# A change to a kernel

A Trainium2 kernel in raw Bass. Each change is traced through the code before it is run; then its result is given, and at the end why.

## The inputs

From the reference program:

~~~python
kernel_name = 'mk_conv_preact_d2_conv_nchw1024_r2_9e8e17'
~~~

The reference program's inputs, by name, type and shape:

~~~text
x: float32 [16, 512, 32, 32]
L0_conv_W: float32 [8, 64, 576]
L0_conv_b: float32 [8, 64]
L1_conv_conv1_w: float32 [128, 512]
L1_conv_conv1_b: float32 [128]
L1_conv_bn1_g: float32 [128]
L1_conv_bn1_b: float32 [128]
L1_conv_bn1_m: float32 [128]
L1_conv_bn1_v: float32 [128]
L1_conv_off_w: float32 [18, 128, 3, 3]
L1_conv_off_b: float32 [18]
L1_conv_dconv_w: float32 [128, 128, 3, 3]
L1_conv_dconv_b: float32 [128]
L1_conv_bn2_g: float32 [128]
L1_conv_bn2_b: float32 [128]
L1_conv_bn2_m: float32 [128]
L1_conv_bn2_v: float32 [128]
L1_conv_conv2_w: float32 [512, 128]
L1_conv_conv2_b: float32 [512]
L1_conv_bn3_g: float32 [512]
L1_conv_bn3_b: float32 [512]
L1_conv_bn3_m: float32 [512]
L1_conv_bn3_v: float32 [512]
~~~

## The kernel

This version passes the check below.

~~~python
import concourse.bass as bass
from concourse import mybir
from contextlib import ExitStack
def build_program(nc, x, w_group, b_group, w_in, w_off, b_off, w_def, w_out, bn, eye, fold, blocks, offset_fold,
                  grid, tables, out):
    f32, f16, i32, u32 = mybir.dt.float32, mybir.dt.float16, mybir.dt.int32, mybir.dt.uint32
    ALU = mybir.AluOpType
    ACT = mybir.ActivationFunctionType
    IMAGES, CHANNELS, HEIGHT, WIDTH = 16, 512, 32, 32
    PIX = HEIGHT * WIDTH
    HALF = PIX // 2
    HROWS = HEIGHT // 2
    QUADS = CHANNELS // 128
    GROUPS = 8
    GIN = CHANNELS // GROUPS
    TAPS = 9
    PITCH = WIDTH + 2
    PLANE = PITCH * (HEIGHT + 2)
    TILES = 9
    ROWS = TILES * 128
    HPLANE = PITCH * (HEIGHT + 3)
    NDX = ROWS + PITCH
    CH = 128
    OFFS = 2 * TAPS
    CHUNKS = 2 * TAPS
    SLOTS = CHUNKS
    SHIFT = 7
    RING = 3
    TBUFS = 3
    PER = 4
    ROW = 4 * CH
    COLS = PIX // GIN
    XBUFS = 4
    EPS = 1e-5
    ctx = ExitStack()
    with ctx:
        def sb(name, shape, dt):
            return ctx.enter_context(nc.sbuf_tensor("sb_" + name, shape, dt))
        def sem(name):
            return ctx.enter_context(nc.semaphore(name))
        xs = sb("xs", [128, XBUFS, QUADS, PIX], f32)
        split1 = sb("split1", [128, GROUPS, PLANE], f16)
        wg = sb("wg", [128, GROUPS, TAPS, 2 * GIN], f16)
        conv_sb = sb("conv_sb", [128, 3, PIX], f32)
        norm1 = sb("norm1", [128, PIX], f32)
        diff = sb("diff", [128, NDX + 2 * ROWS], f32)
        h_sb = sb("h_sb", [128, HPLANE], f32)
        h_split = sb("h_split", [128, 2, HPLANE], f16)
        table_sb = sb("table_sb", [128, TBUFS, ROW], f32)
        rows = sb("rows", [128, RING * PER, ROW], f32)
        val = sb("val", [128, 2, PER * CH], f32)
        valT = sb("valT", [128, 2, HALF], f32)
        w1 = sb("w1", [128, QUADS * CH], f32)
        w1_norm = sb("w1_norm", [128, QUADS * CH], f32)
        wo = sb("wo", [128, TAPS, 64], f16)
        wd = sb("wd", [128, TAPS * CH], f32)
        w2 = sb("w2", [128, QUADS * 128], f32)
        mid = sb("mid", [128, HALF], f32)
        res = sb("res", [128, QUADS, HALF], f32)
        eye_sb = sb("eye_sb", [128, 128], f32)
        blocks_sb = sb("blocks_sb", [128, 128], f32)
        fold_sb = sb("fold_sb", [128, GIN], f32)
        ofold_sb = sb("ofold_sb", [128, 2 * OFFS], f32)
        grid_sb = sb("grid_sb", [128, 8 * OFFS], f32)
        bias0 = sb("bias0", [128, GROUPS], f32)
        bias_off = sb("bias_off", [128, 1], f32)
        eps_sb = sb("eps_sb", [128, 1], f32)
        bn_sb = sb("bn_sb", [128, 6, 5], f32)
        bn_s = sb("bn_s", [128, 6], f32)
        bn_t = sb("bn_t", [128, 6], f32)
        bn_tmp = sb("bn_tmp", [128, 6], f32)
        raw2 = sb("raw2", [128, 2, 6], f32)
        sums1 = sb("sums1", [128, 2, QUADS], f32)
        mv2 = sb("mv2", [128, QUADS, 2], f32)
        gs1 = sb("gs1", [128, 6, QUADS], f32)
        gs2 = sb("gs2", [128, 6, QUADS], f32)
        h_bias = sb("h_bias", [128, 1], f32)
        pos = sb("pos", [128, 8 * OFFS], f32)
        posi = sb("posi", [128, 8 * OFFS], i32)
        posf = sb("posf", [128, 8 * OFFS], f32)
        posg = sb("posg", [128, 8 * OFFS], f32)
        frac = sb("frac", [128, 2, 8, TAPS, 2], f32)
        ridx = sb("ridx", [128, 2, 8, TAPS], i32)
        dx, dy, dxy = diff[:, 0:NDX], diff[:, NDX:NDX + ROWS], diff[:, NDX + ROWS:NDX + 2 * ROWS]
        offs_sb = w1_norm
        raw_wg = rows[:, :, :].rearrange("p a b -> p (a b)")[:, 0:GROUPS * TAPS * GIN]
        raw_wo = diff[:, 0:TAPS * OFFS]
        banks = [ctx.enter_context(nc.psum_tensor(f"bank{n}", [128, 512], f32)) for n in range(8)]
        pair_ps = banks[0:2]
        shuf_ps = banks[2]
        small_ps = banks[3]
        stat1_ps = small_ps[:, 0:2 * QUADS]
        stat2_ps = small_ps[:, 2 * QUADS:4 * QUADS]
        shift_ps = small_ps[:, 32:33]
        offT_ps = small_ps[:, 64:64 + 8 * OFFS]
        valT_ps = banks[4:6]
        def_ps = banks[6]
        out_ps = banks[7]
        weights_in = sem("weights_in")
        consts_in = sem("consts_in")
        pool_passed = sem("pool_passed")
        dve_passed = sem("dve_passed")
        zeroed = sem("zeroed")
        w_high = sem("w_high")
        w_low = sem("w_low")
        bn_chain = sem("bn_chain")
        bn_sqrt = sem("bn_sqrt")
        x_loaded = [[sem(f"x_loaded{p}{q}") for q in range(QUADS)] for p in (0, 1)]
        sums_done = sem("sums_done")
        mean1_done = sem("mean1_done")
        read1_done = sem("read1_done")
        chain1 = sem("chain1")
        var1_done = sem("var1_done")
        root1_done = sem("root1_done")
        scale1_done = sem("scale1_done")
        norm1_done = sem("norm1_done")
        low1_done = sem("low1_done")
        stats2_done = sem("stats2_done")
        agg2_chain = sem("agg2_chain")
        mean2_done = sem("mean2_done")
        read2_done = sem("read2_done")
        square2 = sem("square2")
        recip2 = sem("recip2")
        var2_done = sem("var2_done")
        root2_done = sem("root2_done")
        scale2_done = sem("scale2_done")
        w1_done = sem("w1_done")
        shift_done = sem("shift_done")
        bias_done = sem("bias_done")
        conv_done = sem("conv_done")
        conv_out = sem("conv_out")
        shuf_done = sem("shuf_done")
        mid_done = sem("mid_done")
        in_done = sem("in_done")
        h_done = sem("h_done")
        h_high = sem("h_high")
        h_low = sem("h_low")
        diff_done = sem("diff_done")
        tile_done = sem("tile_done")
        tile_out = sem("tile_out")
        tile_stored = [sem(f"tile_stored{n}") for n in range(TBUFS)]
        off_done = sem("off_done")
        off_out = sem("off_out")
        offT_done = sem("offT_done")
        pos_chain = sem("pos_chain")
        pos_done = sem("pos_done")
        gathered = [sem(f"gathered{n}") for n in range(RING)]
        lerp_y = sem("lerp_y")
        val_done = sem("val_done")
        valT_done = sem("valT_done")
        val_out = sem("val_out")
        def_done = sem("def_done")
        d_out = sem("d_out")
        out_done = sem("out_done")
        relu_done = sem("relu_done")
        sum_done = sem("sum_done")
        stored = [sem(f"stored{n}") for n in range(QUADS)]
        N_CONSTS = 12
        def count(per, image, n):
            total = image * per + n
            return max(total, 0) if isinstance(image, int) else total
        def run(eng, step):
            for t in (-2, -1, 0, 1):
                step(t, t % XBUFS, t >= 1, t >= 0, t >= -1, True)
            with eng.Fori(0, (IMAGES - 4) // XBUFS) as j:
                for k in range(2, 2 + XBUFS):
                    step(XBUFS * j + k, k % XBUFS, True, True, True, True)
            step(IMAGES - 2, (IMAGES - 2) % XBUFS, True, True, True, False)
            step(IMAGES - 1, (IMAGES - 1) % XBUFS, True, True, False, False)
            step(IMAGES, IMAGES % XBUFS, True, False, False, False)
        CONV_FIRST = {3: (3, 0), 4: (3, 1), 5: (4, 1), 6: (5, 0), 7: (5, 1), 8: (6, 1), 9: (7, 0), 10: (7, 1),
                      12: (0, 1), 13: (1, 1)}
        CONV_THEN = {4: (4, 0), 7: (6, 0), 11: (0, 0), 12: (1, 0), 16: (2, 0), 17: (2, 1)}
        NEXT_CONV = 11
        OUT_LATE = (6, 9)
        SHUFFLE = {5: (1, 0), 6: (1, 1), 8: (2, 0), 9: (2, 1), 10: (3, 0), 11: (3, 1), 15: (0, 0), 16: (0, 1)}
        NEXT_SHUFFLE = 12
        STATS = {2: 0, 7: 1, 10: 2, 12: 3}
        PARTS2 = (slice(0, 3), slice(3, 4))
        MEAN2, VAR2, ROOT2, SCALE2 = (11, 13), (11, 13), (11, 13), (12, 14)
        W1 = {13: (0, 1, 2), 14: (3,)}
        IN_CONV = {14: (0, 1), 15: (2, 3)}
        SHIFT_SLOT = 15
        H_SLOT = 16
        OFFSET = {17: 0, 0: 1, 1: 2, 2: 3}
        TABLE = {0: (1, 3), 1: (1, 3), 2: (1, 3), 3: (0, 1, 3)}
        TRANSPOSE_OFFSETS, COORDINATES = 3, 4
        SUMS = {0: 0, 2: 1, 4: 2, 5: 3}
        MEAN1, VAR1, ROOT1, SCALE1 = 6, 8, 8, 9
        APPLY = {9: 0, 11: 1, 13: 2, 15: 3}
        def tile_at(s, place):
            if place not in TABLE.get(s, ()):
                return None
            return sum(len(TABLE[r]) for r in TABLE if r < s) + TABLE[s].index(place)
        def plane(ap, row, col, nrows):
            v = ap[:, row * PITCH:(row + nrows) * PITCH]
            return v.rearrange("p (r c) -> p r c", c=PITCH)[:, :, col:col + WIDTH]
        def chunk_at(s, lag, t, tail, b):
            v = s - SHIFT - lag
            if v >= 0:
                return (t, 0, v) if b else (None, 0, 0)
            return (t - 1, 1, v + CHUNKS) if tail and v + CHUNKS >= 0 else (None, 0, 0)
        def outputs_at(s, lag, t, tail, b):
            for q in range(QUADS):
                image, back, c = chunk_at(s, lag + q, t, tail, b)
                if image is not None and c % TAPS == TAPS - 1:
                    yield image, back, c // TAPS, q
        block = ctx.enter_context(nc.Block())
        @block.sync
        def _(sp):
            def load_constants():
                sp.wait_ge(zeroed, 1)
                for dst, src in ((blocks_sb[:, :], blocks), (bias0[0:64, :], b_group), (bn_sb[:, :, :], bn),
                                 (fold_sb[:, :], fold), (w1[:, :], w_in), (bias_off[0:OFFS, :], b_off),
                                 (bias_off[64:64 + OFFS, :], b_off), (eye_sb[:, :], eye),
                                 (ofold_sb[:, :], offset_fold), (grid_sb[:, :], grid), (wd[:, :], w_def),
                                 (w2[:, :], w_out)):
                    sp.dma_start(dst, src).then_inc(consts_in, 16)
            def step(t, u, tail, b, a2, a1):
                new = t + 2
                if a1:
                    sp.wait_ge(sum_done, count(2 * QUADS, t - 2, 2 * QUADS))
                    sp.wait_ge(sums_done, count(2 * QUADS, t, 2 * QUADS))
                    for q in range(QUADS):
                        sp.dma_start(xs[:, (u + 2) % XBUFS, q, :], x[bass.ds(new, 1), q].rearrange("a p n -> (a p) n"))\
                          .then_inc(x_loaded[u % 2][q], 16)
                if not a2:
                    if a1:
                        load_constants()
                for s in range(SLOTS):
                    for m in [tile_at(s, place) for place in TABLE.get(s, ())] if b else ():
                        sp.wait_ge(tile_out, count(TILES, t, m + 1))
                        sp.dma_start(tables[u % 2][m * 128:(m + 1) * 128, :], table_sb[:, m % TBUFS, :])\
                          .then_inc(tile_stored[m % TBUFS], 16)
                    for image, _, half, q in outputs_at(s, 5, t, tail, b):
                        sp.wait_ge(sum_done, count(2 * QUADS, image, half * QUADS + q + 1))
                        dst = out[bass.ds(image, 1), q].rearrange("a p n -> (a p) n")
                        sp.dma_start(dst[:, half * HALF:(half + 1) * HALF], res[:, q, :]).then_inc(stored[q], 16)
            run(sp, step)
            for q in range(QUADS):
                sp.wait_ge(stored[q], 16 * IMAGES * 2)
        @block.gpsimd
        def _(pool):
            def step(t, u, tail, b, a2, a1):
                if not b:
                    return
                pool.wait_ge(pos_done, count(1, t, 1))
                for n in range(TBUFS):
                    pool.wait_ge(tile_stored[n], count(16 * TILES // TBUFS, t, 16 * TILES // TBUFS))
                for c in range(CHUNKS):
                    half, k = divmod(c, TAPS)
                    pool.wait_ge(val_done, count(CHUNKS, t, c - RING + 1))
                    pool.sem_inc(pool_passed, 1)
                    for i in range(PER):
                        pool.indirect_dma_start(
                            out=rows[:, (c % RING) * PER + i, :], out_offset=None, in_=tables[u % 2],
                            in_offset=bass.IndirectOffsetOnAxis(
                                ap=ridx[:, u % 2, half * PER + i, k:k + 1].bitcast(u32), axis=0),
                        ).then_inc(gathered[c % RING], 16)
            pool.wait_ge(weights_in, 3 * 16)
            for g in range(GROUPS):
                nc.gpsimd.tensor_copy(wg[:, g, :, 0:GIN], raw_wg[:, g * TAPS * GIN:(g + 1) * TAPS * GIN]
                                      .rearrange("p (k o) -> p k o", o=GIN)).then_inc(w_high, 1)
            pool.wait_ge(zeroed, 2)
            nc.gpsimd.tensor_copy(wo[:, :, 0:OFFS], raw_wo.rearrange("p (k o) -> p k o", o=OFFS)).then_inc(w_high, 1)
            run(pool, step)
        @block.scalar
        def _(act):
            for dst, src in ((raw_wg[0:64, :], w_group), (raw_wg[64:128, :], w_group), (raw_wo, w_off)):
                act.dma_start(dst, src).then_inc(weights_in, 16)
            def batch_norms():
                act.wait_ge(consts_in, 16 * N_CONSTS)
                act.wait_ge(zeroed, 2)
                nc.scalar.activation(bn_tmp[:, :], bn_sb[:, :, 3], ACT.Sqrt, bias=eps_sb[:, 0:1]).then_inc(bn_sqrt, 1)
                act.wait_ge(bn_chain, 4)
            def value_out(image, c):
                act.wait_ge(valT_done, count(CHUNKS, image, c + 1))
                act.wait_ge(def_done, count(CHUNKS, image, c - 1))
                nc.scalar.activation(valT[:, c % 2, :], valT_ps[c % 2][:, :], ACT.Copy).then_inc(val_out, 1)
            def deform_out(image, half):
                act.wait_ge(def_done, count(CHUNKS, image, TAPS * (half + 1)))
                act.wait_ge(out_done, count(2 * QUADS, image, half * QUADS))
                nc.scalar.activation(mid[:, :], def_ps[:, :], ACT.Identity, bias=bn_t[:, 1:2],
                                     scale=bn_s[:, 1:2]).then_inc(d_out, 1)
            def relu_out(image, half, q):
                act.wait_ge(out_done, count(2 * QUADS, image, half * QUADS + q + 1))
                act.wait_ge(stored[q], count(32, image, 16 * half))
                nc.scalar.activation(res[:, q, :], out_ps[:, :], ACT.Relu, bias=bn_t[:, 2 + q:3 + q],
                                     scale=bn_s[:, 2 + q:3 + q]).then_inc(relu_done, 1)
            def conv_to_sbuf(image, g, half):
                act.wait_ge(conv_done, count(2 * GROUPS, image, 2 * g + half + 1))
                act.wait_ge(shuf_done, count(2 * QUADS, image, 2 * ((g - 3) // 2) + 2 if g >= 3 else 0))
                nc.scalar.activation(conv_sb[:, g % 3, half * HALF:(half + 1) * HALF], pair_ps[half][:, :],
                                     ACT.Identity, bias=bias0[:, g:g + 1]).then_inc(conv_out, 1)
            def step(t, u, tail, b, a2, a1):
                nxt, new = t + 1, t + 2
                un = (u + 2) % XBUFS
                def sum1(q, n):
                    act.wait_ge(x_loaded[u % 2][q], (new - u % 2) * 8 + 16)
                    if q == n == 0:
                        act.wait_ge(low1_done, count(2 * QUADS, new, 0))
                        act.wait_ge(mean1_done, count(1, new, 0))
                    act.wait_ge(sums_done, count(2 * QUADS, new, 2 * q + n))
                    nc.scalar.activation(norm1[:, :], xs[:, un, q, :], (ACT.Identity, ACT.Square)[n],
                                         accum_out=sums1[:, n, q:q + 1]).then_inc(sums_done, 1)
                def apply1(q):
                    act.wait_ge(scale1_done, count(1, new, 1))
                    act.wait_ge(low1_done, count(2 * QUADS, new, 2 * q))
                    nc.scalar.activation(norm1[:, :], xs[:, un, q, :], ACT.Identity, bias=gs1[:, 4, q:q + 1],
                                         scale=gs1[:, 3, q:q + 1]).then_inc(norm1_done, 1)
                def high1(q, e):
                    act.wait_ge(conv_done, count(2 * GROUPS, nxt, 4 * q + 4))
                    p = slice(64 * e, 64 * e + 64)
                    nc.scalar.activation(
                        plane(split1[p, 2 * q + e, :], 1, 1, HEIGHT),
                        xs[p, un, q, :].rearrange("p (r c) -> p r c", c=WIDTH), ACT.Identity,
                        bias=gs1[p, 4, q:q + 1], scale=gs1[p, 3, q:q + 1]).then_inc(norm1_done, 1)
                def root2(part):
                    quads = PARTS2[part]
                    act.wait_ge(var2_done, count(2, nxt, part + 1))
                    nc.scalar.activation(gs2[:, 2, quads], gs2[:, 1, quads], ACT.Sqrt, bias=eps_sb[:, 0:1])\
                      .then_inc(root2_done, 1)
                def scale_w1(q):
                    act.wait_ge(scale2_done, count(2, nxt, 1 + q // 3))
                    act.wait_ge(in_done, count(2, nxt, 0))
                    act.wait_ge(offT_done, count(1, t, 1))
                    w = slice(q * CH, (q + 1) * CH)
                    nc.scalar.activation(w1_norm[:, w], w1[:, w], ACT.Identity, scale=gs2[:, 3, q:q + 1])\
                      .then_inc(w1_done, 1)
                def h_out():
                    act.wait_ge(bias_done, count(1, nxt, 1))
                    act.wait_ge(tile_done, count(TILES, nxt, 0))
                    act.wait_ge(h_low, count(1, nxt, 0))
                    act.wait_ge(diff_done, count(3, nxt, 0))
                    for half in (0, 1):
                        act.wait_ge(in_done, count(2, nxt, half + 1))
                        nc.scalar.activation(
                            plane(h_sb[:, :], 1 + half * HROWS, 1, HROWS),
                            pair_ps[half][:, :].rearrange("p (r c) -> p r c", c=WIDTH), ACT.Relu,
                            bias=h_bias[:, 0:1], scale=bn_s[:, 0:1]).then_inc(h_done, 1)
                    act.wait_ge(h_done, count(2, nxt, 2))
                    act.wait_ge(off_done, count(1, nxt, 0))
                    nc.scalar.activation(h_split[:, 0, :], h_sb[:, :], ACT.Copy).then_inc(h_high, 1)
                def tile_to_sbuf(m):
                    act.wait_ge(tile_done, count(TILES, t, m + 1))
                    act.wait_ge(tile_stored[m % TBUFS], count(16 * TILES // TBUFS, t, 16 * (m // TBUFS)))
                    nc.scalar.activation(table_sb[:, m % TBUFS, :], shuf_ps[:, :], ACT.Copy).then_inc(tile_out, 1)
                def offsets_out():
                    act.wait_ge(off_done, count(1, t, 1))
                    act.wait_ge(in_done, count(2, t, 2))
                    nc.scalar.activation(offs_sb[:, :], small_ps[:, :], ACT.Identity, bias=bias_off[:, 0:1])\
                      .then_inc(off_out, 1)
                for s in range(SLOTS):
                    if s == 0 and a2:
                        conv_to_sbuf(nxt, *CONV_THEN[SLOTS - 1])
                    if s - 1 in CONV_THEN and (a1 if s > NEXT_CONV else a2):
                        conv_to_sbuf(new if s > NEXT_CONV else nxt, *CONV_THEN[s - 1])
                    if a2 and s == H_SLOT:
                        h_out()
                    image, _, c = chunk_at(s, 3, t, tail, b)
                    if image is not None and c % TAPS == TAPS - 1:
                        deform_out(image, c // TAPS)
                    if a1 and not a2 and s == MEAN1:
                        batch_norms()
                    if b and s == TRANSPOSE_OFFSETS:
                        offsets_out()
                    if a1 and s == ROOT1:
                        act.wait_ge(var1_done, count(1, new, 1))
                        nc.scalar.activation(gs1[:, 2, :], gs1[:, 1, :], ACT.Sqrt, bias=eps_sb[:, 0:1])\
                          .then_inc(root1_done, 1)
                    if b and tile_at(s, 0) is not None:
                        tile_to_sbuf(tile_at(s, 0))
                    if a1 and s in SUMS:
                        sum1(SUMS[s], 0)
                    if s in CONV_FIRST and s not in OUT_LATE and (a1 if s >= NEXT_CONV else a2):
                        conv_to_sbuf(new if s >= NEXT_CONV else nxt, *CONV_FIRST[s])
                    image, _, c = chunk_at(s, 1, t, tail, b)
                    if image is not None:
                        value_out(image, c)
                    for q in W1.get(s, ()) if a2 else ():
                        scale_w1(q)
                    if a2 and s in ROOT2:
                        root2(ROOT2.index(s))
                    for image, _, half, q in outputs_at(s, 4, t, tail, b):
                        relu_out(image, half, q)
                    if b and tile_at(s, 1) is not None:
                        tile_to_sbuf(tile_at(s, 1))
                    if a1 and s in APPLY:
                        apply1(APPLY[s])
                        high1(APPLY[s], 0)
                    if s in OUT_LATE and a2:
                        conv_to_sbuf(nxt, *CONV_FIRST[s])
                    if a1 and s in SUMS:
                        sum1(SUMS[s], 1)
                    if a1 and s in APPLY:
                        high1(APPLY[s], 1)
                    if b and tile_at(s, 3) is not None:
                        tile_to_sbuf(tile_at(s, 3))
            run(act, step)
        @block.vector
        def _(dve):
            nc.vector.memset(bias0[:, :], 0.0)
            nc.vector.memset(bias_off[:, :], 0.0).then_inc(zeroed, 1)
            nc.vector.memset(split1[:, :, :].rearrange("p a b -> p (a b)").bitcast(f32), 0.0)
            nc.vector.memset(wo[:, :, :].rearrange("p a b -> p (a b)").bitcast(f32), 0.0)
            nc.vector.memset(h_sb[:, :], 0.0)
            nc.vector.memset(eps_sb[:, :], EPS).then_inc(zeroed, 1)
            for g in range(GROUPS):
                dve.wait_ge(w_high, g + 1)
                nc.vector.tensor_tensor(wg[:, g, :, GIN:2 * GIN], raw_wg[:, g * TAPS * GIN:(g + 1) * TAPS * GIN]
                                        .rearrange("p (k o) -> p k o", o=GIN), wg[:, g, :, 0:GIN], ALU.subtract)
            dve.wait_ge(w_high, GROUPS + 1)
            nc.vector.tensor_tensor(wo[:, :, OFFS:2 * OFFS], raw_wo.rearrange("p (k o) -> p k o", o=OFFS),
                                    wo[:, :, 0:OFFS], ALU.subtract).then_inc(w_low, 1)
            dve.wait_ge(bn_sqrt, 1)
            nc.vector.reciprocal(bn_t[:, :], bn_tmp[:, :]).then_inc(bn_chain, 1)
            dve.wait_ge(bn_chain, 1)
            nc.vector.tensor_tensor(bn_s[:, :], bn_t[:, :], bn_sb[:, :, 0], ALU.mult)
            nc.vector.tensor_tensor(bn_tmp[:, :], bn_sb[:, :, 4], bn_sb[:, :, 2], ALU.subtract).then_inc(bn_chain, 1)
            dve.wait_ge(bn_chain, 2)
            nc.vector.tensor_tensor(bn_t[:, :], bn_tmp[:, :], bn_s[:, :], ALU.mult).then_inc(bn_chain, 1)
            dve.wait_ge(bn_chain, 3)
            nc.vector.tensor_tensor(bn_t[:, :], bn_t[:, :], bn_sb[:, :, 1], ALU.add).then_inc(bn_chain, 1)
            def step(t, u, tail, b, a2, a1):
                nxt, new = t + 1, t + 2
                def interpolate(image, parity, c):
                    half, k = divmod(c, TAPS)
                    first = (c % RING) * PER
                    dve.wait_ge(gathered[c % RING],
                                count(16 * PER * CHUNKS // RING, image, 16 * PER * (c // RING + 1)))
                    for i in range(PER):
                        r = rows[:, first + i, :]
                        op = nc.vector.scalar_tensor_tensor(
                            r[:, 0:2 * CH], r[:, 2 * CH:4 * CH], frac[:, parity, half * PER + i, k, 0:1],
                            r[:, 0:2 * CH], ALU.mult, ALU.add)
                    op.then_inc(lerp_y, 1)
                    dve.wait_ge(valT_done, count(CHUNKS, image, c - 1))
                    dve.wait_ge(lerp_y, count(CHUNKS, image, c + 1))
                    for i in range(PER):
                        r = rows[:, first + i, :]
                        op = nc.vector.scalar_tensor_tensor(
                            val[:, c % 2, i * CH:(i + 1) * CH], r[:, CH:2 * CH],
                            frac[:, parity, half * PER + i, k, 1:2], r[:, 0:CH], ALU.mult, ALU.add)
                    op.then_inc(val_done, 1)
                def add_residual(image, buf, half, q):
                    dve.wait_ge(relu_done, count(2 * QUADS, image, half * QUADS + q + 1))
                    nc.vector.tensor_tensor(res[:, q, :], res[:, q, :],
                                            xs[:, buf, q, half * HALF:(half + 1) * HALF], ALU.add)\
                      .then_inc(sum_done, 1)
                def variance1():
                    dve.wait_ge(mean1_done, count(1, new, 1))
                    nc.vector.tensor_scalar(gs1[:, 0:2, :].rearrange("p a b -> p (a b)"), stat1_ps, 1.0 / PIX, None,
                                            ALU.mult).then_inc(read1_done, 1)
                    dve.wait_ge(read1_done, count(1, new, 1))
                    nc.vector.tensor_tensor(gs1[:, 5, :], gs1[:, 0, :], gs1[:, 0, :], ALU.mult).then_inc(chain1, 1)
                    dve.wait_ge(chain1, count(2, new, 1))
                    nc.vector.tensor_tensor(gs1[:, 1, :], gs1[:, 1, :], gs1[:, 5, :], ALU.subtract)\
                      .then_inc(var1_done, 1)
                def scale1():
                    dve.wait_ge(root1_done, count(1, new, 1))
                    nc.vector.reciprocal(gs1[:, 3, :], gs1[:, 2, :]).then_inc(chain1, 1)
                    dve.wait_ge(chain1, count(2, new, 2))
                    nc.vector.scalar_tensor_tensor(gs1[:, 4, :], gs1[:, 0, :], -1.0, gs1[:, 3, :], ALU.mult,
                                                   ALU.mult).then_inc(scale1_done, 1)
                def low1(q):
                    for e in (0, 1):
                        p, o = slice(64 * e, 64 * e + 64), slice(64 - 64 * e, 128 - 64 * e)
                        dve.wait_ge(norm1_done, count(3 * QUADS, new, 3 * q + e + 2))
                        nc.vector.tensor_tensor(
                            plane(split1[o, 2 * q + e, :], 1, 1, HEIGHT),
                            norm1[p, :].rearrange("p (r c) -> p r c", c=WIDTH),
                            plane(split1[p, 2 * q + e, :], 1, 1, HEIGHT), ALU.subtract).then_inc(low1_done, 1)
                def add_shuffled(image, buf, q, half):
                    dve.wait_ge(shuf_done, count(2 * QUADS, image, 2 * q + half + 1))
                    h = slice(half * HALF, (half + 1) * HALF)
                    nc.vector.tensor_tensor(xs[:, buf, q, h], shuf_ps[:, :], xs[:, buf, q, h], ALU.add)\
                      .then_inc(mid_done, 1)
                def statistics2(q):
                    dve.wait_ge(mid_done, count(2 * QUADS, nxt, 2 * q + 2))
                    for a in (0, 1):
                        op = nc.vector.bn_stats(raw2[:, a, :], xs[:, (u + 1) % XBUFS, q, a * HALF:(a + 1) * HALF])
                    op.then_inc(agg2_chain, 1)
                    dve.wait_ge(agg2_chain, count(2 * QUADS, nxt, 2 * q + 1))
                    dve.wait_ge(mean2_done, count(2, nxt, 0))
                    dve.sem_inc(dve_passed, 1)
                    nc.vector.bn_aggr(mv2[:, q, :], raw2[:, :, :]).then_inc(agg2_chain, 1)
                    dve.wait_ge(agg2_chain, count(2 * QUADS, nxt, 2 * q + 2))
                    nc.vector.scalar_tensor_tensor(mv2[:, q, 1:2], mv2[:, q, 0:1], mv2[:, q, 0:1], mv2[:, q, 1:2],
                                                   ALU.mult, ALU.add).then_inc(stats2_done, 1)
                def variance2(part):
                    quads = PARTS2[part]
                    dve.wait_ge(mean2_done, count(2, nxt, part + 1))
                    nc.vector.tensor_copy(gs2[:, 0:2, quads], stat2_ps.rearrange("p (q m) -> p m q", m=2)[:, :, quads])\
                      .then_inc(read2_done, 1)
                    dve.wait_ge(read2_done, count(2, nxt, part + 1))
                    nc.vector.tensor_tensor(gs2[:, 5, quads], gs2[:, 0, quads], gs2[:, 0, quads], ALU.mult)\
                      .then_inc(square2, 1)
                    dve.wait_ge(square2, count(2, nxt, part + 1))
                    nc.vector.tensor_tensor(gs2[:, 1, quads], gs2[:, 1, quads], gs2[:, 5, quads], ALU.subtract)\
                      .then_inc(var2_done, 1)
                def scale2(part):
                    quads = PARTS2[part]
                    dve.wait_ge(root2_done, count(2, nxt, part + 1))
                    nc.vector.reciprocal(gs2[:, 3, quads], gs2[:, 2, quads]).then_inc(recip2, 1)
                    dve.wait_ge(recip2, count(2, nxt, part + 1))
                    nc.vector.scalar_tensor_tensor(gs2[:, 4, quads], gs2[:, 0, quads], -1.0, gs2[:, 3, quads],
                                                   ALU.mult, ALU.mult).then_inc(scale2_done, 1)
                def bias_of_h():
                    dve.wait_ge(shift_done, count(1, nxt, 1))
                    nc.vector.tensor_scalar(h_bias[:, :], shift_ps, bn_s[:, 0:1], bn_t[:, 0:1], ALU.mult, ALU.add)\
                      .then_inc(bias_done, 1)
                def differences():
                    dve.wait_ge(h_high, count(1, nxt, 1))
                    nc.vector.tensor_tensor(h_split[:, 1, :], h_sb[:, :], h_split[:, 0, :], ALU.subtract)\
                      .then_inc(h_low, 1)
                    dve.wait_ge(tile_done, count(TILES, nxt, 0))
                    nc.vector.tensor_tensor(dx, h_sb[:, 1:NDX + 1], h_sb[:, 0:NDX], ALU.subtract)\
                      .then_inc(diff_done, 1)
                    nc.vector.tensor_tensor(dy, h_sb[:, PITCH:PITCH + ROWS], h_sb[:, 0:ROWS], ALU.subtract)\
                      .then_inc(diff_done, 1)
                    dve.wait_ge(diff_done, count(3, nxt, 1))
                    nc.vector.tensor_tensor(dxy, dx[:, PITCH:PITCH + ROWS], dx[:, 0:ROWS], ALU.subtract)\
                      .then_inc(diff_done, 1)
                def coordinates():
                    dve.wait_ge(offT_done, count(1, t, 1))
                    nc.vector.tensor_tensor(pos[:, :], offT_ps[:, :], grid_sb[:, :], ALU.add).then_inc(pos_chain, 1)
                    dve.wait_ge(pos_chain, count(8, t, 1))
                    nc.vector.tensor_scalar(pos[:, :], pos[:, :], -1.0, float(HEIGHT), ALU.max, ALU.min)\
                      .then_inc(pos_chain, 1)
                    dve.wait_ge(pos_chain, count(8, t, 2))
                    nc.vector.tensor_copy(posi[:, :], pos[:, :]).then_inc(pos_chain, 1)
                    dve.wait_ge(pos_chain, count(8, t, 3))
                    nc.vector.tensor_copy(posf[:, :], posi[:, :]).then_inc(pos_chain, 1)
                    dve.wait_ge(pos_chain, count(8, t, 4))
                    nc.vector.tensor_tensor(posg[:, :], posf[:, :], pos[:, :], ALU.is_gt).then_inc(pos_chain, 1)
                    dve.wait_ge(pos_chain, count(8, t, 5))
                    nc.vector.tensor_tensor(posf[:, :], posf[:, :], posg[:, :], ALU.subtract).then_inc(pos_chain, 1)
                    dve.wait_ge(pos_chain, count(8, t, 6))
                    nc.vector.tensor_scalar(posf[:, :], posf[:, :], float(HEIGHT - 1), None, ALU.min)\
                      .then_inc(pos_chain, 1)
                    dve.wait_ge(pos_chain, count(8, t, 7))
                    yx = posf[:, :].rearrange("p (a b c) -> p a b c", b=TAPS, c=2)
                    row = posg[:, 0:8 * TAPS].rearrange("p (a b) -> p a b", b=TAPS)
                    nc.vector.scalar_tensor_tensor(row, yx[:, :, :, 0], float(PITCH), yx[:, :, :, 1], ALU.mult,
                                                   ALU.add).then_inc(pos_chain, 1)
                    dve.wait_ge(pos_chain, count(8, t, 8))
                    nc.vector.tensor_scalar(ridx[:, u % 2, :, :], row, float(PITCH + 1), None, ALU.add)
                    nc.vector.tensor_tensor(frac[:, u % 2, :, :, :].rearrange("p a b c -> p (a b c)"), pos[:, :],
                                            posf[:, :], ALU.subtract).then_inc(pos_done, 1)
                for s in range(SLOTS):
                    if a1 and s == VAR1:
                        variance1()
                    if a1 and s == SCALE1:
                        scale1()
                    image, back, c = chunk_at(s, 0, t, tail, b)
                    if image is not None:
                        interpolate(image, (u - back) % 2, c)
                    if s - 1 in SHUFFLE and (a1 if s > NEXT_SHUFFLE else a2):
                        if s > NEXT_SHUFFLE:
                            add_shuffled(new, (u + 2) % XBUFS, *SHUFFLE[s - 1])
                        else:
                            add_shuffled(nxt, (u + 1) % XBUFS, *SHUFFLE[s - 1])
                    if a2 and s in STATS:
                        statistics2(STATS[s])
                    if a2 and s in VAR2:
                        variance2(VAR2.index(s))
                    if a2 and s in SCALE2:
                        scale2(SCALE2.index(s))
                    if a2 and s == SHIFT_SLOT + 1:
                        bias_of_h()
                    for image, back, half, q in outputs_at(s, 5, t, tail, b):
                        add_residual(image, (u - back) % XBUFS, half, q)
                    if a1 and s - 1 in APPLY:
                        low1(APPLY[s - 1])
                    if b and s == COORDINATES:
                        coordinates()
                    if a2 and s == H_SLOT + 1:
                        differences()
            run(dve, step)
        @block.tensor
        def _(pe):
            pe.wait_ge(consts_in, 16 * N_CONSTS)
            def transpose_values(image, c):
                pe.wait_ge(val_done, count(CHUNKS, image, c + 1))
                pe.wait_ge(val_out, count(CHUNKS, image, c - 1))
                for i in range(PER):
                    op = nc.tensor.transpose(valT_ps[c % 2][:, i * CH:(i + 1) * CH],
                                             val[:, c % 2, i * CH:(i + 1) * CH], eye_sb[:, :])
                op.then_inc(valT_done, 1)
            def deform(image, c):
                half, k = divmod(c, TAPS)
                pe.wait_ge(val_out, count(CHUNKS, image, c + 1))
                if k == 0:
                    pe.wait_ge(d_out, count(2, image, half))
                nc.tensor.matmul(def_ps[:, :], wd[:, k * CH:(k + 1) * CH], valT[:, c % 2, :], start=k == 0,
                                 stop=k == TAPS - 1).then_inc(def_done, 1)
            def out_conv(image, half, q):
                if q == 0:
                    pe.wait_ge(d_out, count(2, image, half + 1))
                pe.wait_ge(relu_done, count(2 * QUADS, image, half * QUADS + q))
                nc.tensor.matmul(out_ps[:, :], w2[:, q * 128:(q + 1) * 128], mid[:, :], start=True, stop=True)\
                  .then_inc(out_done, 1)
            def group_conv(image, g, half):
                pe.wait_ge(w_low, 1)
                pe.wait_ge(low1_done, count(2 * QUADS, image, g + 1))
                pe.wait_ge(conv_out, count(2 * GROUPS, image, 2 * g + half - 1))
                if g == 2:
                    pe.wait_ge(h_done, count(2, image - 1, half + 1))
                for k in range(TAPS):
                    ky, kx = divmod(k, 3)
                    op = nc.tensor.matmul(pair_ps[half][:, :], wg[:, g, k, :],
                                          plane(split1[:, g, :], ky + half * HROWS, kx, HROWS),
                                          start=k == 0, stop=k == TAPS - 1)
                op.then_inc(conv_done, 1)
            def shuffle(image, q, half):
                pe.wait_ge(conv_out, count(2 * GROUPS, image, 4 * q + 4))
                pe.wait_ge(mid_done, count(2 * QUADS, image, 2 * q + half))
                if q == 1 and half == 0:
                    pe.wait_ge(tile_out, count(TILES, image - 1, TILES))
                for e in (0, 1):
                    for jj in range(COLS // 2):
                        j = half * (COLS // 2) + jj
                        op = nc.tensor.matmul(
                            shuf_ps[64 * e:64 * e + 64, jj * GIN:(jj + 1) * GIN],
                            conv_sb[:, (2 * q + e) % 3, j:j + COLS * (GIN - 1) + 1:COLS], fold_sb[:, :],
                            start=True, stop=True)
                op.then_inc(shuf_done, 1)
            def offset_conv(image, quarter, third):
                half, part = divmod(quarter, 2)
                if quarter == third == 0:
                    pe.wait_ge(bias_done, count(1, image, 1))
                    pe.wait_ge(h_high, count(1, image, 1))
                if quarter == 1 and third == 0:
                    pe.wait_ge(h_low, count(1, image, 1))
                for k in range(3 * third, 3 * third + 3):
                    ky, kx = divmod(k, 3)
                    op = nc.tensor.matmul(small_ps[64 * half:64 * half + 64, :], wo[:, k, :],
                                          plane(h_split[:, part, :], ky + half * HROWS, kx, HROWS),
                                          start=part == k == 0, stop=part == 1 and k == TAPS - 1)
                if quarter == 3 and third == 2:
                    op.then_inc(off_done, 1)
            def step(t, u, tail, b, a2, a1):
                nxt, new = t + 1, t + 2
                def mean1():
                    pe.wait_ge(sums_done, count(2 * QUADS, new, 2 * QUADS))
                    pe.wait_ge(pos_done, count(1, t, 1))
                    nc.tensor.matmul(stat1_ps, blocks_sb[:, :], sums1[:, :, :].rearrange("p a b -> p (a b)"),
                                     start=True, stop=True).then_inc(mean1_done, 1)
                def mean2(part):
                    quads = PARTS2[part]
                    pe.wait_ge(stats2_done, count(QUADS, nxt, quads.stop))
                    if part == 1:
                        pe.wait_ge(read2_done, count(2, nxt, 1))
                    elif a1:
                        pe.wait_ge(read1_done, count(1, new, 1))
                    else:
                        pe.wait_ge(pos_done, count(1, t, 1))
                    nc.tensor.matmul(stat2_ps[:, 2 * quads.start:2 * quads.stop], blocks_sb[:, :],
                                     mv2[:, quads, :].rearrange("p a b -> p (a b)"), start=True, stop=True)\
                      .then_inc(mean2_done, 1)
                def in_conv(q):
                    pe.wait_ge(w1_done, count(QUADS, nxt, q + 1))
                    for half in (0, 1):
                        if q == 0 and a1:
                            pe.wait_ge(conv_out, count(2 * GROUPS, new, 3 + half))
                        elif q == 0:
                            pe.wait_ge(conv_out, count(2 * GROUPS, nxt, 2 * GROUPS - 1 + half))
                        op = nc.tensor.matmul(pair_ps[half][:, :], w1_norm[:, q * CH:(q + 1) * CH],
                                              xs[:, (u + 1) % XBUFS, q, half * HALF:(half + 1) * HALF],
                                              start=q == 0, stop=q == QUADS - 1)
                        if q == QUADS - 1:
                            op.then_inc(in_done, 1)
                def shift_product():
                    pe.wait_ge(scale2_done, count(2, nxt, 2))
                    for q in range(QUADS):
                        op = nc.tensor.matmul(shift_ps, w1[:, q * CH:(q + 1) * CH], gs2[:, 4, q:q + 1], start=q == 0,
                                              stop=q == QUADS - 1)
                    op.then_inc(shift_done, 1)
                def table_tile(m):
                    if m == 0:
                        pe.wait_ge(mid_done, count(2 * QUADS, nxt, 2) if a2 else count(2 * QUADS, t, 2 * QUADS))
                        pe.wait_ge(diff_done, count(3, t, 3))
                    else:
                        pe.wait_ge(tile_out, count(TILES, t, m))
                    r = slice(m * 128, (m + 1) * 128)
                    for i, src in enumerate((h_sb[:, r], dx[:, r], dy[:, r], dxy[:, r])):
                        op = nc.tensor.transpose(shuf_ps[:, i * CH:(i + 1) * CH], src, eye_sb[:, :])
                    op.then_inc(tile_done, 1)
                def transpose_offsets():
                    pe.wait_ge(off_out, count(1, t, 1))
                    by_block = offT_ps.rearrange("p (h i c) -> p i h c", h=2, i=PER)
                    for i in range(PER):
                        op = nc.tensor.matmul(by_block[:, i], offs_sb[:, i * 128:(i + 1) * 128], ofold_sb[:, :],
                                              start=True, stop=True)
                    op.then_inc(offT_done, 1)
                def offsets_and_table(s, place):
                    image = nxt if s == SLOTS - 1 else t
                    if s in OFFSET and (a2 if s == SLOTS - 1 else b) and place < 3:
                        offset_conv(image, OFFSET[s], place)
                    if b and tile_at(s, place) is not None:
                        table_tile(tile_at(s, place))
                for s in range(SLOTS):
                    conv_of = (new if s >= NEXT_CONV else nxt) if (a1 if s >= NEXT_CONV else a2) else None
                    if a1 and s == MEAN1:
                        mean1()
                    if a2 and s in MEAN2:
                        mean2(MEAN2.index(s))
                    if s < SLOTS - 1:
                        offsets_and_table(s, 0)
                    if conv_of is not None and s in CONV_FIRST:
                        group_conv(conv_of, *CONV_FIRST[s])
                    image, _, c = chunk_at(s, 1, t, tail, b)
                    if image is not None:
                        transpose_values(image, c)
                    if a2 and s == SHIFT_SLOT:
                        shift_product()
                    if s < SLOTS - 1:
                        offsets_and_table(s, 1)
                    for q in IN_CONV.get(s, ()) if a2 else ():
                        in_conv(q)
                    if s in SHUFFLE and (a1 if s >= NEXT_SHUFFLE else a2):
                        shuffle(new if s >= NEXT_SHUFFLE else nxt, *SHUFFLE[s])
                    if conv_of is not None and s in CONV_THEN:
                        group_conv(conv_of, *CONV_THEN[s])
                    if s == SLOTS - 1:
                        offsets_and_table(s, 0)
                        offsets_and_table(s, 1)
                    offsets_and_table(s, 2)
                    if b and s == TRANSPOSE_OFFSETS:
                        transpose_offsets()
                    image, _, c = chunk_at(s, 2, t, tail, b)
                    if image is not None:
                        deform(image, c)
                    for image, _, half, q in outputs_at(s, 3, t, tail, b):
                        out_conv(image, half, q)
                    offsets_and_table(s, 3)
            run(pe, step)
def constants():
    import numpy as np
    eye = np.eye(128, dtype=np.float32)
    fold = np.concatenate([np.eye(64, dtype=np.float32)] * 2)
    blocks = np.kron(np.eye(8, dtype=np.float32), np.full((16, 16), 1 / 16, np.float32))
    offset_fold = np.zeros((128, 36), np.float32)
    for half in (0, 1):
        for part in (0, 1):
            for n in range(18):
                offset_fold[64 * half + 18 * part + n, 18 * half + n] = 1
    grid = np.zeros((128, 8, 9, 2), np.float32)
    for p in range(128):
        for i in range(8):
            for k in range(9):
                y, x = divmod(i * 128 + p, 32)
                grid[p, i, k] = (y + k // 3 - 1, x + k % 3 - 1)
    return eye, fold, blocks, offset_fold, grid.reshape(128, -1)
def kernel(x, L0_conv_W, L0_conv_b, L1_conv_conv1_w, L1_conv_conv1_b, L1_conv_bn1_g, L1_conv_bn1_b, L1_conv_bn1_m,
           L1_conv_bn1_v, L1_conv_off_w, L1_conv_off_b, L1_conv_dconv_w, L1_conv_dconv_b, L1_conv_bn2_g,
           L1_conv_bn2_b, L1_conv_bn2_m, L1_conv_bn2_v, L1_conv_conv2_w, L1_conv_conv2_b, L1_conv_bn3_g,
           L1_conv_bn3_b, L1_conv_bn3_m, L1_conv_bn3_v):
    import numpy as np
    import concourse.bacc as bacc
    from concourse.bass_utils import run_bass_kernel_spmd
    def wide(*vectors):
        return np.stack([np.asarray(v).reshape(-1, 128).T for v in vectors], axis=-1)
    eye, fold, blocks, offset_fold, grid = constants()
    bn = np.concatenate([
        wide(L1_conv_bn1_g, L1_conv_bn1_b, L1_conv_bn1_m, L1_conv_bn1_v, L1_conv_conv1_b),
        wide(L1_conv_bn2_g, L1_conv_bn2_b, L1_conv_bn2_m, L1_conv_bn2_v, L1_conv_dconv_b),
        wide(L1_conv_bn3_g, L1_conv_bn3_b, L1_conv_bn3_m, L1_conv_bn3_v, L1_conv_conv2_b)], axis=1)
    arrays = {
        "x": np.asarray(x).reshape(16, 4, 128, 1024),
        "w_group": np.asarray(L0_conv_W).reshape(8, 64, 64, 9).transpose(2, 0, 3, 1).reshape(64, -1),
        "b_group": np.asarray(L0_conv_b).T,
        "w_in": np.asarray(L1_conv_conv1_w).T.reshape(4, 128, 128).transpose(1, 0, 2).reshape(128, -1),
        "w_off": np.asarray(L1_conv_off_w).reshape(18, 128, 9).transpose(1, 2, 0).reshape(128, -1),
        "b_off": np.asarray(L1_conv_off_b).reshape(18, 1),
        "w_def": np.asarray(L1_conv_dconv_w).reshape(128, 128, 9).transpose(1, 2, 0).reshape(128, -1),
        "w_out": np.asarray(L1_conv_conv2_w).T,
        "bn": bn, "eye": eye, "fold": fold, "blocks": blocks, "offset_fold": offset_fold, "grid": grid,
    }
    arrays = {name: np.ascontiguousarray(a) for name, a in arrays.items()}
    nc = bacc.Bacc("TRN2", target_bir_lowering=False, num_devices=1)
    args = [nc.dram_tensor(name, a.shape, mybir.dt.from_np(a.dtype), kind="ExternalInput").ap()
            for name, a in arrays.items()]
    tables = [nc.dram_tensor(f"table{n}", (9 * 128, 512), mybir.dt.float32, kind="Internal").ap() for n in (0, 1)]
    out = nc.dram_tensor("out", (16, 4, 128, 1024), mybir.dt.float32, kind="ExternalOutput").ap()
    build_program(nc, *args, tables, out)
    r = run_bass_kernel_spmd(nc, [arrays], core_ids=[0])
    return r.results[0]["out"].reshape(16, 512, 32, 32)
~~~

## The check

Each version is built for the chip and then run in the instruction-level simulator with its race detector on. The run must end, and the outputs must be finite and agree with the reference within bounds. A version can fail by a data race, a semaphore race, a deadlock, NaN or inf, wrong values, a read of memory that it has not written, or a refusal by the build. The simulator fills memory that was never written with NaN and refuses most reads of bytes that still belong to an earlier tile.

## Change 1, to the kernel above

~~~diff
--- before.py
+++ after.py
@@ -102,6 +102,7 @@
         dve_passed = sem("dve_passed")
         zeroed = sem("zeroed")
         w_high = sem("w_high")
+        w_rounded = sem("w_rounded")
         w_low = sem("w_low")
         bn_chain = sem("bn_chain")
         bn_sqrt = sem("bn_sqrt")
@@ -156,6 +157,7 @@
         sum_done = sem("sum_done")
         stored = [sem(f"stored{n}") for n in range(QUADS)]
         N_CONSTS = 12
+        POOL_GROUPS = 5
         def count(per, image, n):
             total = image * per + n
             return max(total, 0) if isinstance(image, int) else total
@@ -168,9 +170,9 @@
             step(IMAGES - 2, (IMAGES - 2) % XBUFS, True, True, True, False)
             step(IMAGES - 1, (IMAGES - 1) % XBUFS, True, True, False, False)
             step(IMAGES, IMAGES % XBUFS, True, False, False, False)
-        CONV_FIRST = {3: (3, 0), 4: (3, 1), 5: (4, 1), 6: (5, 0), 7: (5, 1), 8: (6, 1), 9: (7, 0), 10: (7, 1),
+        CONV_FIRST = {3: (3, 1), 4: (4, 0), 5: (4, 1), 6: (5, 0), 7: (5, 1), 8: (6, 1), 9: (7, 0), 10: (7, 1),
                       12: (0, 1), 13: (1, 1)}
-        CONV_THEN = {4: (4, 0), 7: (6, 0), 11: (0, 0), 12: (1, 0), 16: (2, 0), 17: (2, 1)}
+        CONV_THEN = {2: (3, 0), 7: (6, 0), 11: (0, 0), 12: (1, 0), 16: (2, 0), 17: (2, 1)}
         NEXT_CONV = 11
         OUT_LATE = (6, 9)
         SHUFFLE = {5: (1, 0), 6: (1, 1), 8: (2, 0), 9: (2, 1), 10: (3, 0), 11: (3, 1), 15: (0, 0), 16: (0, 1)}
@@ -183,7 +185,7 @@
         SHIFT_SLOT = 15
         H_SLOT = 16
         OFFSET = {17: 0, 0: 1, 1: 2, 2: 3}
-        TABLE = {0: (1, 3), 1: (1, 3), 2: (1, 3), 3: (0, 1, 3)}
+        TABLE = {0: (1, 3), 1: (1, 3), 2: (0, 1, 3), 3: (1, 3)}
         TRANSPOSE_OFFSETS, COORDINATES = 3, 4
         SUMS = {0: 0, 2: 1, 4: 2, 5: 3}
         MEAN1, VAR1, ROOT1, SCALE1 = 6, 8, 8, 9
@@ -258,11 +260,9 @@
                                 ap=ridx[:, u % 2, half * PER + i, k:k + 1].bitcast(u32), axis=0),
                         ).then_inc(gathered[c % RING], 16)
             pool.wait_ge(weights_in, 3 * 16)
-            for g in range(GROUPS):
+            for g in range(POOL_GROUPS, GROUPS):
                 nc.gpsimd.tensor_copy(wg[:, g, :, 0:GIN], raw_wg[:, g * TAPS * GIN:(g + 1) * TAPS * GIN]
                                       .rearrange("p (k o) -> p k o", o=GIN)).then_inc(w_high, 1)
-            pool.wait_ge(zeroed, 2)
-            nc.gpsimd.tensor_copy(wo[:, :, 0:OFFS], raw_wo.rearrange("p (k o) -> p k o", o=OFFS)).then_inc(w_high, 1)
             run(pool, step)
         @block.scalar
         def _(act):
@@ -405,11 +405,19 @@
             nc.vector.memset(wo[:, :, :].rearrange("p a b -> p (a b)").bitcast(f32), 0.0)
             nc.vector.memset(h_sb[:, :], 0.0)
             nc.vector.memset(eps_sb[:, :], EPS).then_inc(zeroed, 1)
+            dve.wait_ge(weights_in, 3 * 16)
+            for g in range(POOL_GROUPS):
+                nc.vector.tensor_copy(wg[:, g, :, 0:GIN], raw_wg[:, g * TAPS * GIN:(g + 1) * TAPS * GIN]
+                                      .rearrange("p (k o) -> p k o", o=GIN))
+            dve.wait_ge(zeroed, 2)
+            nc.vector.tensor_copy(wo[:, :, 0:OFFS], raw_wo.rearrange("p (k o) -> p k o", o=OFFS))\
+              .then_inc(w_rounded, 1)
+            dve.wait_ge(w_rounded, 1)
             for g in range(GROUPS):
-                dve.wait_ge(w_high, g + 1)
+                if g >= POOL_GROUPS:
+                    dve.wait_ge(w_high, g - POOL_GROUPS + 1)
                 nc.vector.tensor_tensor(wg[:, g, :, GIN:2 * GIN], raw_wg[:, g * TAPS * GIN:(g + 1) * TAPS * GIN]
                                         .rearrange("p (k o) -> p k o", o=GIN), wg[:, g, :, 0:GIN], ALU.subtract)
-            dve.wait_ge(w_high, GROUPS + 1)
             nc.vector.tensor_tensor(wo[:, :, OFFS:2 * OFFS], raw_wo.rearrange("p (k o) -> p k o", o=OFFS),
                                     wo[:, :, 0:OFFS], ALU.subtract).then_inc(w_low, 1)
             dve.wait_ge(bn_sqrt, 1)
~~~

### Trace

1. The hunks, in order.
- New semaphore `w_rounded`, and the constant `POOL_GROUPS = 5`.
- `CONV_FIRST`/`CONV_THEN`: conv (3,0) moves from first-of-slot-3 to then-of-slot-2, (3,1) from first 4 to first 3, (4,0) from then 4 to first 4. These touch `pair_ps[0]`, `pair_ps[1]`, `conv_sb`, `conv_done`, `conv_out`.
- `TABLE`: slot 2 gets places (0,1,3), slot 3 gets (1,3). These touch `shuf_ps`, `table_sb`, `tile_done`, `tile_out`, `tile_stored`.
- GpSimd prologue: it rounds only groups 5 to 7, and its `zeroed` wait and its `wo` copy go.
- Vector prologue: it waits `weights_in` 48, copies groups 0 to 4, waits `zeroed` 2, copies `wo`, increments and waits `w_rounded`, then subtracts with `w_high` waits only for g >= 5. The wait for `GROUPS + 1` goes.

2. Weight input. Three DMAs raise `weights_in` by 16 each and nothing else raises it. Both engines wait for 48, the full total, so no partial count can satisfy either wait. The new Vector reads of `raw_wg` (in `rows`) and `raw_wo` (in `diff`) are therefore behind all the data. The ACT queue issues these DMAs before any wait, so the Vector wait can be met.

3. `wo`. The memset covers all 64 columns of each tap; the copy then writes 0:18. The copy sits behind `dve.wait_ge(zeroed, 2)`, whose second increment is on the later `eps_sb` memset. The Vector queue is strict FIFO, and that engine-attached increment follows the earlier memset. The subtract reads `wo[:, :, 0:OFFS]` after `w_rounded` 1, on that very copy. The first overlap is closed by `zeroed`, the second by `w_rounded`.

4. `wg`. Are groups 0 to 4 complete when the subtract reads them? They precede the `wo` copy on the same FIFO engine, and the wait on its increment stands between; the Trainium skill warns that a same-engine read-after-write needs such a semaphore, and here it is present. Groups 5, 6, 7 wait `w_high` 1, 2, 3; GpSimd issues exactly three increments in that order. Nothing waits for 8 or 9 any more. GpSimd writes groups 5 to 7 while Vector writes 0 to 4: disjoint bytes. The copies are fp32 to fp16, SBUF to SBUF, with shapes [128, 9, 64] and [128, 9, 18], legal on Vector.

5. Removed waits. GpSimd's `zeroed` wait guarded only its `wo` copy, which is gone. Vector's wait for 9 guarded that same copy. GpSimd later gathers into `rows`, over `raw_wg`: is that behind all readers? The first gather waits `pos_done` 1, which Vector raises long after its subtracts; those had waited for `w_high` 3. `diff` is overwritten by Vector itself in `differences`, after many waited steps. PE waits `w_low` 1, on the last subtract, which now covers Vector's copies and GpSimd's alike. Order is retained.

6. Conv order. PE issues (2,0) at 16, (2,1) at 17, then (3,0) at 2, (3,1) at 3, (4,0) at 4, (4,1) at 5. That is still index order 4, 5, 6, 7, 8, 9. ACT drains (2,0) at the start of 17, (2,1) at the start of the next slot 0, (3,0) at the start of slot 3 through `s - 1 in CONV_THEN`, then (3,1) in slot 3, (4,0) in slot 4, (4,1) in slot 5. The order matches, so `conv_out` values keep their meaning.

7. Values for (3,0), with t = -1 and image 0: `low1_done` >= 4, reached at slot 12 of t = -2; `conv_out` >= 5, meaning (2,0) is drained, which ACT did at slot 17. That frees `pair_ps[0]`. For (3,1): `conv_out` >= 6, drained at slot 0. ACT's write to `conv_sb[:, 0]` waits `shuf_done` >= 2, from shuffles at 15 and 16 of the preceding step. For a middle t = 6 the image is 7 and all counts shift by its multiples. At t = 15, `a2` is false and neither engine issues these convs. `high1(1)` still waits `conv_done` 8 before rewriting groups 2 and 3 of `split1`.

8. Tile indices. Slots 0 and 1 give 0 to 3; slot 2 gives 4, 5, 6 at places 0, 1, 3; slot 3 gives 7, 8 at places 1, 3. PE, ACT and SP all derive them from `tile_at`, nine in total. Each PE tile m after tile 0 waits `tile_out` m before overwriting `shuf_ps`. Shuffle (1,0), the next user of that bank, is at slot 5 and waits for all nine.

9. Could slot 2 form a cycle? PE tile 4 needs `tile_out` 4, done by ACT at the end of slot 1. ACT copies tile 4 at place 0, before `value_out`. PE then transposes the values, and issues tile 5 on `tile_out` 5. ACT's `value_out` needs that transpose, which precedes tile 5 on PE. ACT's `relu_out` q=1 needs the out conv of slot 1. ACT drains tile 5. PE runs conv (3,0), the offset third, `deform`, out conv q=2 (needing relu q=1, before tile 5 on ACT), then tile 6 on `tile_out` 6. ACT drains tile 6 at place 3 after `sum1(1, 1)`. No edge points backwards.

10. Slot 3. ACT first drains (3,0), already issued by PE. `offsets_out` needs `off_done`, raised at slot 2 place 2. Next it drains (3,1), issued by PE before the slot's value transpose. PE tile 7 needs `tile_out` 7; tile 8 needs 8, from ACT's place 1. `transpose_offsets` needs `off_out`, earlier on ACT. It progresses.

11. Stores. ACT tile 4 needs `tile_stored[1]` 16 (tile 1, SP slot 0); tile 6 needs `tile_stored[0]` 32 (tile 3, SP slot 1); tiles 7 and 8 need tiles 4 and 5, in SP slot 2. SP stores 4, 5, 6 before its q=0 output in that slot; could tile 6 depend on that output? Its relu buffer q=0 is next needed at slot 10, so no. Each ring semaphore has its former store completed before the next ACT overwrite, so two stores never share it in flight.

12. No fault was found. The riskiest new access is Vector's subtract reading `wg[:, g, :, 0:GIN]` just after its own copies, closed by `dve.wait_ge(w_rounded, 1)`; next is conv (3,0) overwriting `pair_ps[0]`, closed by its `conv_out` wait. The forecast is that the version passes.

Verdict before the run: it passes the check (chance of passing: 94 in 100).

### Result

The version passed the check.

## Why change 1 passed

A near version failed with a data race:

~~~text
RaceCondition: Single-core race (core 0)
WRITE(sb_wo) without proper synchronization with prior op WRITE(sb_wo) which is DVE instruction #4, but this WRITE is only synchronized with DVE instructions through #0.
Prior Instruction I-5600 : DVE Memset out=[dt.float32@sb_wo_set:[[288, 128], [1, 288]]] mode=Const constant=0 
Current Instruction I-5609 : DVE TensorCopy out=[dt.float16@sb_wo_set:[[576, 128], [64, 9], [1, 18]]] in=[dt.float32@sb_diff_set:[[3490, 128], [1, 162]]]  update:S[w_rounded]++1
~~~

From that version to this one:

~~~diff
--- before.py
+++ after.py
@@ -410,4 +410,5 @@
                 nc.vector.tensor_copy(wg[:, g, :, 0:GIN], raw_wg[:, g * TAPS * GIN:(g + 1) * TAPS * GIN]
                                       .rearrange("p (k o) -> p k o", o=GIN))
+            dve.wait_ge(zeroed, 2)
             nc.vector.tensor_copy(wo[:, :, 0:OFFS], raw_wo.rearrange("p (k o) -> p k o", o=OFFS))\
               .then_inc(w_rounded, 1)
~~~

The easiest place to break was the rounding of `wo` after its move to Vector. In the passing kernel GpSimd did that copy behind `pool.wait_ge(zeroed, 2)`; change 1 removes both, so Vector needs a completion wait on its own earlier memset.

The near version lacked it. Its message pairs `I-5600`, the `wo` memset and fourth Vector instruction, with `I-5609`, the `wo` copy that updates `w_rounded`, and says the copy is synchronized only "through #0". Position on the same queue did not count, and the `weights_in` wait covers DMAs only.

The single differing line, `dve.wait_ge(zeroed, 2)`, closes the pair. `zeroed` gets one increment on the `bias_off` memset and one on the `eps_sb` memset; the second comes after the `wo` memset in Vector order. The message states only that the pair was unsynchronized; the pass shows that the checker accepts this later increment as covering the memset.

The subtracts then read the rounded halves behind `dve.wait_ge(w_rounded, 1)` and `w_high` 1 to 3. The moved convs keep their index order and `conv_out` waits, and each tile after tile 0 still waits for its predecessor's `tile_out`.

On a chip this is likely a checker matter. The Trainium skill reports stale same-engine reads between consecutive Vector ops, removed by one intervening op; here two memsets and five copies intervene. It gives no write-after-write measurement, and the near version on a chip is not run.

The trace in hindsight. Step 3 decided it: it placed the memset and the copy on the same bytes of `wo` and closed the pair with `dve.wait_ge(zeroed, 2)`, the exact line whose absence failed. Step 12 ranked the `wg` read behind `w_rounded` as riskiest; the near run shows the `wo` overwrite as a pair the checker does reject. The pass also supports steps 6 to 11 in the simulator: the conv order and the tile cycle across slots 2 and 3 neither raced nor hung. No step rested on left-out lines.

To carry over. When a copy moves onto the engine that earlier zeroed its destination, check that a completion wait covering that memset moves with it; this checker did not accept same-queue order for the two Vector writes.
